# A change to a kernel

A Trainium2 kernel in Tile. Each change is traced through the code before it is run; then its result is given, and at the end why.

## The inputs

The reference program's inputs, by name, type and shape:

~~~text
L0_attn_x: float32 [16, 256, 128]
L0_attn_Wqkv: float32 [384, 128]
L0_attn_Wo: float32 [128, 128]
L0_attn_log_xi: float32 [16]
L0_attn_pi_gate_logit: float32 [16]
L0_attn_e_gate_logit: float32 [16]
L0_ffn_wg: float32 [128, 8]
L0_ffn_w_gate: float32 [8, 128, 512]
L0_ffn_w_down: float32 [8, 512, 128]
L1_attn_Wq: float32 [128, 128]
L1_attn_bq: float32 [128]
L1_attn_Wk: float32 [128, 128]
L1_attn_bk: float32 [128]
L1_attn_Wv: float32 [128, 128]
L1_attn_bv: float32 [128]
L1_attn_q_scale: float32 [8]
L1_attn_q_bias: float32 [8]
L1_attn_k_scale: float32 [8]
L1_attn_k_bias: float32 [8]
L1_attn_v_scale: float32 [8]
L1_attn_v_bias: float32 [8]
L1_attn_Wo: float32 [128, 128]
L1_attn_bo: float32 [128]
L1_ffn_W1: float32 [8, 128, 512]
L1_ffn_b1: float32 [8, 512]
L1_ffn_W2: float32 [8, 256, 128]
L1_ffn_b2: float32 [8, 128]
L1_ffn_Wr: float32 [128, 8]
L1_ffn_br: float32 [8]
~~~

## The kernel

This version passes the check below. Parts that the changes do not touch are left out, as marked.

~~~python
from contextlib import ExitStack
import math
import numpy as np
import concourse.bass as bass
import concourse.tile as tile
from concourse import mybir
from concourse._compat import with_exitstack
F32 = mybir.dt.float32
F32R = mybir.dt.float32r
BF = mybir.dt.bfloat16
I32 = mybir.dt.int32
AF = mybir.ActivationFunctionType
ALU = mybir.AluOpType
AX = mybir.AxisListType
PSUM = bass.MemoryType.PSUM
DRAM = bass.MemoryType.DRAM
T = 4096
NT = 32
D = 128
E = 8
CAP = 1024
NB = 16
S = 256
NT0 = 64
NT1 = 71
SQ8 = math.sqrt(8.0)
TWO_PI = 2.0 * math.pi
# ... lines 28 to 30 left out
RND = 12582912.0
GT = 8
LA = 14
FR = 84
TP = 3
@with_exitstack
def tile_macaron(ctx: ExitStack, tc: tile.TileContext, A, out, phases=("m0", "a0", "m0", "m1", "a1", "m1")):
    nc = tc.nc
    V, G, SC, PE, SY = nc.vector, nc.gpsimd, nc.scalar, nc.tensor, nc.sync
    cp = ctx.enter_context(tc.tile_pool(name="cp", bufs=1))
    dp = ctx.enter_context(tc.tile_pool(name="dp", bufs=1, space=DRAM))
    lp = ctx.enter_context(tc.tile_pool(name="lp", bufs=2))
    def const(name, shape, dt=F32):
        return cp.tile(shape, dt, tag=name, name=name)
    def load(name, shape=None, dt=F32):
        ap = A[name]
        t = const(name, list(shape or ap.shape), dt)
        SY.dma_start(t, ap)
        return t
    X = const("X", [128, NT, D])
    for g in range(4):
        SY.dma_start(X[:, 8 * g : 8 * g + 8, :], A["x"][g * 1024 : (g + 1) * 1024, :].rearrange("(t p) d -> p t d", p=128))
    ident = load("ident")
# ... lines 54 to 71 left out
    oneb = const("oneb", [128, 128], BF)
    G.memset(oneb, 1.0)
    XN = dp.tile([T, D], F32, tag="XN", name="XN")
    def pool(st, name, bufs, space=None, side=None):
        kw = {} if space is None else {"space": space}
        if side:
            kw["side"] = side
        return st.enter_context(tc.tile_pool(name=name, bufs=bufs, reuse_waits="tile", **kw))
    def ln_stats(pl, t0, n, shift, act):
        mv = pl.tile([128, n, 2], F32, tag="ln_mv", name="ln_mv")
        for i in range(n):
            st = pl.tile([128, 6], F32, tag="ln_st", name="ln_st")
            V.bn_stats(st, X[:, t0 + i, :])
            V.bn_aggr(mv[:, i, :], st)
        h = pl.tile([128, n], F32, tag="ln_h", name="ln_h")
        V.tensor_scalar(h, mv[:, :, 1], -0.5, -0.5e-5, ALU.mult, ALU.add)
        y = pl.tile([128, n], F32, tag="ln_r", name="ln_r")
# ... lines 89 to 91 left out
        else:
            ti = pl.tile([128, n], I32, tag="ln_i", name="ln_i")
            v = pl.tile([128, n], F32, tag="ln_v", name="ln_v")
# ... lines 95 to 97 left out
        a = pl.tile([128, n], F32, tag="ln_a", name="ln_a")
        for _ in range(1 if act else 3):
# ... lines 100 to 102 left out
        b = pl.tile([128, n], F32, tag="ln_b", name="ln_b")
        V.scalar_tensor_tensor(b, mv[:, :, 0], -1.0, y, ALU.mult, ALU.mult)
        if shift:
            V.tensor_scalar(b, b, shift, None, ALU.add)
        return y, b
    def ln_steps(pl, t0, n, shift):
        mv = pl.tile([128, n, 2], F32, tag="ln_mv", name="ln_mv")
        st = pl.tile([128, n, 6], F32, tag="ln_st", name="ln_st")
# ... lines 111 to 116 left out
        y = pl.tile([128, n], F32, tag="ln_r", name="ln_r")
        SC.activation(y, mv[:, :, 1], AF.Ln, bias=eps5)
        h = pl.tile([128, n], F32, tag="ln_h", name="ln_h")
        V.tensor_scalar(h, mv[:, :, 1], -0.5, -0.5e-5, ALU.mult, ALU.add)
        yield 1
        SC.activation(y, y, AF.Exp, scale=-0.5)
        yield 1
        a = pl.tile([128, n], F32, tag="ln_a", name="ln_a")
# ... lines 125 to 130 left out
        b = pl.tile([128, n], F32, tag="ln_b", name="ln_b")
        V.scalar_tensor_tensor(b, mv[:, :, 0], -1.0, y, ALU.mult, ALU.mult)
        yield 1
        if shift:
            V.tensor_scalar(b, b, shift, None, ALU.add)
            yield 1
        return y, b
    def drain(g):
        while True:
            try:
                next(g)
            except StopIteration as e:
                return e.value
    class Routing:
        def __init__(self, layer):
            self.layer = layer
            self.W = W0 if layer == 0 else W1
            self.nt = NT0 if layer == 0 else NT1
            self.LG = const("LG", [128, NT, E])
            self.MK = const("MK", [128, 2, NT, E], BF)
# ... lines 151 to 156 left out
            self.fidx = const("fidx", [128, 2, NT], I32)
            self.gidx = const("gidx", [128, NT1], I32)
            self.sidx = const("sidx", [128, NT1], I32)
            self.PI = const("PI", [128, 2, 2, NT0])
            self.eid = const("eid", [1, NT1], I32) if layer == 1 else None
        def r1(self, t0, n, pp, wk, act):
            sh = 1.0 / D if self.layer == 1 else 0.0
            r, b = (yield from ln_steps(wk, t0, n, sh)) if act else ln_stats(lp, t0, n, sh, act)
            xn = wk.tile([128, n, D], F32, tag="rxn", name="rxn")
            for i in range(n):
# ... lines 167 to 169 left out
            tp = pp.tile([128, n * 128], F32, tag="mx", name="rtp")
            for i in range(n):
                PE.transpose(tp[:, i * 128 : (i + 1) * 128], xn[:, i, :], ident)
            yield 1
            xT = wk.tile([128, n * 128], F32, tag="rxT", name="rxT")
            SC.activation(xT, tp, AF.Copy)
            yield TP
            pl = pp.tile([128, n, E], F32, tag="mx", name="rpl")
            for i in range(n):
                PE.matmul(pl[:, i, :], lhsT=xT[:, i * 128 : (i + 1) * 128], rhs=self.W["wr"], start=True, stop=True)
            yield 1
            SC.activation(self.LG[:, t0 : t0 + n, :], pl, AF.Copy)
            yield 1
        def r2(self, g, pp, wk):
            t = slice(g * GT, (g + 1) * GT)
            lg, MK, WW, MM = self.LG[:, t, :], self.MK[:, :, t, :], self.WW[:, :, t], self.MM[:, :, t]
            def be(a):
                return a.rearrange("p (t o) -> p t o", o=1).to_broadcast([128, GT, E])
            dsc = desc.rearrange("p (o e) -> p o e", o=1).to_broadcast([128, GT, E])
            eq = wk.tile([128, GT, E], F32, tag="eq", name="eq")
# ... lines 190 to 203 left out
            lc = pp.tile([128, 2, GT, E], F32, tag="mx", name="rlc")
            PE.matmul(lc, lhsT=trib, rhs=MK, start=True, stop=False)
            old, new = self.CS[g % 2], self.CS[1 - g % 2]
            if g:
                PE.matmul(lc, lhsT=oneb, rhs=old.rearrange("p c (o e) -> p c o e", o=1).to_broadcast([128, 2, GT, E]), start=False, stop=False)
            for i in range(GT - 1):
                PE.matmul(lc[:, :, i + 1 :, :], lhsT=oneb, rhs=MK[:, :, i : i + 1, :].to_broadcast([128, 2, GT - 1 - i, E]),
                          start=False, stop=i == GT - 2)
            ct = wk.tile([128, 2, E], F32, tag="ct", name="ct")
            yield 1
# ... lines 214 to 220 left out
            lm = wk.tile([128, 2, GT, E], F32, tag="lm", name="lm")
# ... lines 222 to 225 left out
            if self.layer == 0:
# ... lines 227 to 230 left out
                V.tensor_tensor(sl[:, 0], sl[:, 0], self.LO[:, 0, t], ALU.add)
                V.tensor_tensor(sl[:, 1], sl[:, 1], self.LO[:, 1, t], ALU.subtract)
                ov = wk.tile([128, 2, GT], F32, tag="ov", name="ov")
                V.tensor_scalar(ov, self.LO[:, :, t], float(CAP), 65536.0, ALU.is_ge, ALU.mult)
# ... lines 235 to 239 left out
        def slots(self, sl, c, t0, pp, wk):
            nt = self.nt
            k = wk.tile([128, GT], F32, tag="sk", name="sk")
            kb = wk.tile([128, GT], BF, tag="skb", name="skb")
            wb = wk.tile([128, GT], BF, tag="swb", name="swb")
# ... lines 245 to 251 left out
            def be(a, n):
                return a.rearrange("p (o t) -> p o t", o=1).to_broadcast([128, n, GT])
            oh = wk.tile([128, 128, GT], BF, tag="oh", name="oh")
            V.tensor_tensor(oh, iotx, be(wb, 128), ALU.is_equal)
            yield 1
            kv = wk.tile([128, 3, nt, GT], BF, tag="kv", name="kv")
            V.tensor_tensor(kv[:, 2], iotx[:, :nt, :], be(kb, nt), ALU.is_equal)
            yield 1
            V.tensor_tensor(kv[:, 0], kv[:, 2], be((tval0 if self.layer == 0 else tval1)[:, c, t0 : t0 + GT], nt), ALU.mult)
            SC.activation(kv[:, 1], kv[:, 2], AF.Copy, scale=pidx)
            yield 1
            ps = pp.tile([128, 2, nt], F32, tag="mx", name="rpi")
            for i in range(GT):
                PE.matmul(ps, lhsT=oh[:, :, i], rhs=kv[:, 0:2, :, i], start=i == 0, stop=i == GT - 1)
            if self.layer == 0:
                acc = self.PI[:, c]
                first = t0 == 0
            else:
                acc = self.PI.rearrange("p a b n -> p (a b n)")[:, : 2 * nt].rearrange("p (a n) -> p a n", a=2)
                first = t0 == 0 and c == 0
            yield 1
            if first:
                V.tensor_copy(acc, ps)
            else:
                V.tensor_tensor(acc, acc, ps, ALU.add)
            yield 1
            return acc
        def fin1(self, pp, wk):
            nt = self.nt
            tt = pp.tile([128, 2, E], F32, tag="mx", name="rtt")
            PE.matmul(tt, lhsT=oneb, rhs=self.cs, start=True, stop=True)
            def f32(tag, shape, pl=lp):
                return pl.tile(shape, F32, tag="f" + tag, name=tag, bufs=1)
            if self.layer == 0:
# ... lines 286 to 290 left out
                pa = f32("pa", [128, 2, nt])
                V.tensor_tensor(pa, self.PI[:, 0], self.PI[:, 1], ALU.subtract)
                V.tensor_tensor(pa, pa, sel.rearrange("p (o n) -> p o n", o=1).to_broadcast([128, 2, nt]), ALU.mult)
                V.tensor_tensor(pa, pa, self.PI[:, 1], ALU.add)
# ... lines 295 to 299 left out
            else:
# ... lines 301 to 313 left out
                bs = f32("bs", [128, 2, E])
                V.tensor_tensor(bs[:, 0], cu, te, ALU.subtract)
                V.tensor_scalar(bs[:, 0], bs[:, 0], 128.0, None, ALU.mult)
                V.tensor_tensor(bs[:, 1], bs[:, 0], n1, ALU.add)
# ... lines 318 to 331 left out
                V.tensor_copy(self.gidx[:, :nt], tk)
                cmp = f32("cmp", [1, NT1, E], wk)
                V.tensor_tensor(cmp, cu[0:1, :].rearrange("p (o e) -> p o e", o=1).to_broadcast([1, NT1, E]),
                                iot[0:1, :NT1].rearrange("p (t o) -> p t o", o=1).to_broadcast([1, NT1, E]), ALU.is_le)
                ef = f32("ef", [1, NT1])
                V.tensor_reduce(ef, cmp, AX.X, ALU.add)
                V.tensor_scalar(ef, ef, float(E - 1), None, ALU.min)
                V.tensor_copy(self.eid, ef)
                self.left = (pi, tk)
        def fin2(self):
            nt = self.nt
            def f32(tag, shape):
                return lp.tile(shape, F32, tag="f" + tag, name=tag, bufs=1)
            if self.layer == 0:
                n1, sel, pa, tk = self.left
                em = f32("em", [128, nt])
                V.tensor_scalar(em, pa[:, 0], 0.0, 65536.0, ALU.is_equal, ALU.mult)
                V.tensor_tensor(tk, tk, em, ALU.add)
                V.scalar_tensor_tensor(tk, sel, -float(T), tk, ALU.mult, ALU.add)
                V.tensor_scalar(tk, tk, float(T), None, ALU.add)
                V.tensor_copy(self.sidx[:, :nt], tk)
                t2 = f32("t2", [128, NT, E])
                V.tensor_tensor(t2, self.MK[:, 1], n1.rearrange("p (o e) -> p o e", o=1).to_broadcast([128, NT, E]), ALU.mult)
                u = f32("u", [128, 2, NT])
                V.tensor_reduce(u[:, 1], t2, AX.X, ALU.add)
                V.tensor_copy(u[:, 0], self.LO[:, 0])
                V.tensor_tensor(u[:, 1], u[:, 1], self.LO[:, 1], ALU.add)
                kp = f32("kp", [128, 2, NT])
                V.tensor_scalar(kp, u, float(CAP), None, ALU.is_lt)
                self.gates()
                V.tensor_tensor(self.gk, self.gk, kp, ALU.mult)
                V.tensor_scalar(u, self.SL, 0.0, float(E * CAP - 1), ALU.max, ALU.min)
                V.tensor_copy(self.fidx, u)
            else:
                pi, tk = self.left
                em = f32("em", [128, nt])
                V.tensor_scalar(em, pi[:, 0], 0.0, 65536.0, ALU.is_equal, ALU.mult)
                V.tensor_tensor(tk, tk, em, ALU.add)
                V.tensor_scalar(em, pi[:, 0], 0.0, float(T), ALU.is_lt, ALU.mult)
                V.tensor_tensor(tk, tk, em, ALU.add)
                V.tensor_copy(self.sidx[:, :nt], tk)
                self.gates()
                V.tensor_copy(self.fidx, self.SL)
        def gates(self):
            dd = lp.tile([128, NT], F32, tag="dd", name="dd", bufs=1)
            V.tensor_tensor(dd, self.MM[:, 1], self.MM[:, 0], ALU.subtract)
            SC.activation(dd, dd, AF.Tanh, scale=0.5)
            V.tensor_scalar(self.gk[:, 0], dd, -0.25, 0.25, ALU.mult, ALU.add)
            V.tensor_scalar(self.gk[:, 1], dd, 0.25, 0.25, ALU.mult, ALU.add)
        def alone(self, comb):
            with ExitStack() as st:
                pp = pool(st, "rps", 6, PSUM)
                wk = pool(st, "rwk", 2)
                for g in range(NT // GT):
                    for s in range(GT // 4):
                        t0 = g * GT + 4 * s
                        for i in range(4):
                            comb(t0 + i, wk)
                        drain(self.r1(t0, 4, pp, wk, False))
                    drain(self.r2(g, pp, wk))
                self.fin1(pp, wk)
        def last(self):
            with ExitStack() as st:
                pp = pool(st, "fps", 4, PSUM)
                wk = pool(st, "fwk", 2)
                self.fin1(pp, wk)
    def experts(R, scatter, prep=None):
        layer, W = R.layer, R.W
        dst = W["Y"] if scatter else W["EO"]
        key = f"rows{len(groups)}"
        groups.append(key)
        rows = []
        with ExitStack() as st:
            ps = pool(st, "eps", 1, PSUM)
            wk = pool(st, "ewk", 2)
            def emit_rows(eo, j0, n):
                if not scatter:
                    SY.dma_start(dst[j0 * 128 : (j0 + n) * 128, :].rearrange("(t p) d -> p t d", p=128), eo[:, :n, :])
                    return
                for i in range(n):
                    ins = G.indirect_dma_start(out=dst, out_offset=bass.IndirectOffsetOnAxis(ap=R.sidx[:, j0 + i : j0 + i + 1], axis=0),
                                               in_=eo[:, i, :], in_offset=None, bounds_check=2 * T - 1, oob_is_err=False).ins
                    if rows:
                        tc.declare_no_dep(ins, group=key, reason="the rows of two slots are never the same")
                    tc.add_to_no_dep_group(key, ins)
                    rows.append(ins)
            def gather(gx, j0, n):
                for i in range(n):
                    G.indirect_dma_start(out=gx[:, i, :], out_offset=None, in_=XN,
                                         in_offset=bass.IndirectOffsetOnAxis(ap=R.gidx[:, j0 + i : j0 + i + 1], axis=0))
            first = True
            if layer == 0:
                for q in range(NT0 // 4):
                    e = q // 2
                    gx = wk.tile([128, 4, D], F32, tag="gx", name="gx", bufs=3)
                    gather(gx, 4 * q, 4)
                    tp = ps.tile([128, 512], F32, tag="tp", name="tp", bufs=2)
                    for i in range(4):
                        PE.transpose(tp[:, i * 128 : (i + 1) * 128], gx[:, i, :], ident)
                    xh = wk.tile([128, 512], F32R, tag="xh", name="xh")
                    SC.activation(xh, tp, AF.Copy)
                    xl = wk.tile([128, 512], F32R, tag="xl", name="xl")
                    V.tensor_tensor(xl, tp, xh.bitcast(F32), ALU.subtract)
                    hs = []
                    for f in range(4):
                        ph = ps.tile([128, 512], F32, tag="ph", name="ph", bufs=3)
                        wh = W["gh"][:, e, f * 128 : (f + 1) * 128]
                        wl = W["gl"][:, e, f * 128 : (f + 1) * 128]
                        PE.matmul(ph, lhsT=wh, rhs=xh, start=True, stop=False)
                        PE.matmul(ph, lhsT=wl, rhs=xh, start=False, stop=False)
                        PE.matmul(ph, lhsT=wh, rhs=xl, start=False, stop=True)
                        ge = wk.tile([128, 512], F32, tag="ge", name="ge")
                        SC.activation(ge, ph, AF.Gelu)
                        hh = wk.tile([128, 512], F32R, tag="hh", name="hh", bufs=5)
                        V.tensor_copy(hh, ge)
                        hl = wk.tile([128, 512], F32R, tag="hl", name="hl", bufs=5)
                        V.tensor_tensor(hl, ge, hh.bitcast(F32), ALU.subtract)
                        hs.append((hh, hl))
                    if first:
                        R.fin2()
                        first = False
                    if prep is not None and q % 2 == 1:
                        prep(q // 2, ps, wk)
                    po = ps.tile([128, 512], F32, tag="po", name="po")
                    for f in range(4):
                        hh, hl = hs[f]
                        PE.matmul(po, lhsT=W["dh"][:, e, f, :], rhs=hh, start=f == 0, stop=False)
                        PE.matmul(po, lhsT=W["dl"][:, e, f, :], rhs=hh, start=False, stop=False)
                        PE.matmul(po, lhsT=W["dh"][:, e, f, :], rhs=hl, start=False, stop=f == 3)
                    oT = wk.tile([128, 512], F32, tag="oT", name="oT")
                    SC.activation(oT, po, AF.Copy)
                    tq = ps.tile([128, 4, D], F32, tag="tq", name="tq", bufs=2)
                    for i in range(4):
                        PE.transpose(tq[:, i, :], oT[:, i * 128 : (i + 1) * 128], ident)
                    eo = wk.tile([128, 4, D], F32, tag="eo", name="eo")
                    SC.activation(eo, tq, AF.Copy)
                    emit_rows(eo, 4 * q, 4)
            else:
                lastmm = []
                for j0 in range(0, NT1, 2):
                    n = min(2, NT1 - j0)
                    gx = wk.tile([128, 2, D], F32, tag="gx", name="gx", bufs=4)
                    gather(gx, j0, n)
                    tp = ps.tile([128, 256], F32, tag="tp", name="tp", bufs=2)
                    for i in range(n):
                        PE.transpose(tp[:, i * 128 : (i + 1) * 128], gx[:, i, :], ident)
                    xh = wk.tile([128, 256], F32R, tag="xh", name="xh")
                    SC.activation(xh[:, : n * 128], tp[:, : n * 128], AF.Copy)
                    xl = wk.tile([128, 256], F32R, tag="xl", name="xl")
                    V.tensor_tensor(xl[:, : n * 128], tp[:, : n * 128], xh.bitcast(F32)[:, : n * 128], ALU.subtract)
                    eo = wk.tile([128, 2, D], F32, tag="eo", name="eo", bufs=3)
                    for i in range(n):
                        j = j0 + i
                        if len(lastmm) >= 3:
                            with tc.issue_after(lastmm[-3]):
                                r = PE.value_load(R.eid[0:1, j : j + 1], min_val=0, max_val=E - 1)
                        else:
                            r = PE.value_load(R.eid[0:1, j : j + 1], min_val=0, max_val=E - 1)
                        ph = ps.tile([128, 512], F32, tag="ph", name="ph", bufs=3)
                        xs = slice(i * 128, (i + 1) * 128)
                        PE.matmul(ph, lhsT=xh[:, xs], rhs=W["w1h"][:, bass.ds(r, 1), :], start=True, stop=False)
                        PE.matmul(ph, lhsT=xh[:, xs], rhs=W["w1l"][:, bass.ds(r, 1), :], start=False, stop=False)
                        PE.matmul(ph, lhsT=xl[:, xs], rhs=W["w1h"][:, bass.ds(r, 1), :], start=False, stop=True)
                        sa = wk.tile([128, 256], F32, tag="sa", name="sa")
                        SC.activation(sa, ph[:, 0:256], AF.Silu)
                        ac = wk.tile([128, 256], F32, tag="ac", name="ac")
                        V.tensor_tensor(ac, ph[:, 256:512], sa, ALU.mult)
                        ta = ps.tile([128, 256], F32, tag="ta", name="ta")
                        for f in range(2):
                            PE.transpose(ta[:, f * 128 : (f + 1) * 128], ac[:, f * 128 : (f + 1) * 128], ident)
                        aT = wk.tile([128, 256], F32, tag="aT", name="aT")
                        SC.activation(aT, ta, AF.Copy)
                        po = ps.tile([128, D], F32, tag="po", name="po", bufs=2)
                        for f in range(2):
                            PE.matmul(po, lhsT=aT[:, f * 128 : (f + 1) * 128], rhs=W["w2"][:, bass.ds(r, 1), f, :], start=f == 0, stop=False)
                        lastmm.append(PE.matmul(po, lhsT=oneb[0:3, :], rhs=W["b2"][:, bass.ds(r, 1), :], start=False, stop=True).ins)
                        V.tensor_copy(eo[:, i, :], po)
                    if first:
                        R.fin2()
                        first = False
                    emit_rows(eo, j0, n)
        gk, fidx = R.gk, R.fidx
        class Gather:
            def fetch(self, t, pl):
                rw = pl.tile([128, 2, D], F32, tag="rw", name="rw", bufs=4)
                for c in range(2):
                    G.indirect_dma_start(out=rw[:, c, :], out_offset=None, in_=dst, in_offset=bass.IndirectOffsetOnAxis(ap=fidx[:, c, t : t + 1], axis=0))
                return rw
            def add(self, t, c, rw, pool):
                if pool:
                    G.tensor_scalar(rw[:, c, :], rw[:, c, :], gk[:, c, t : t + 1], 0.0, ALU.mult, ALU.add)
                    G.tensor_tensor(X[:, t, :], X[:, t, :], rw[:, c, :], ALU.add)
                else:
                    V.scalar_tensor_tensor(X[:, t, :], rw[:, c, :], gk[:, c, t : t + 1], X[:, t, :], ALU.mult, ALU.add)
        held = {}
        def combine_scatter(t, pl):
            if t % 4 == 0:
                y = pl.tile([128, 2, 4, D], F32, tag="yl", name="yl")
                for c in range(2):
                    ld = SY.dma_start(y[:, c], dst[c * T + t * 128 : c * T + (t + 4) * 128, :].rearrange("(t p) d -> p t d", p=128)).ins
                    for i in rows:
                        tc.add_manual_dep(ld, i.name, mybir.DependencyInfo(mybir.DependencyClass.Sync, mybir.DependencyReason.DATA), reason="rows")
                held["y"] = y
            for c in range(2):
                V.scalar_tensor_tensor(X[:, t, :], held["y"][:, c, t % 4, :], gk[:, c, t : t + 1], X[:, t, :], ALU.mult, ALU.add)
        return combine_scatter if scatter else Gather()
    Y = dp.tile([2 * T, D], F32, tag="Y", name="Y")
    W0 = {"Y": Y, "EO": dp.tile([NT0 * 128, D], F32, tag="EO0", name="EO0")}
    W1 = {"Y": Y, "EO": dp.tile([NT1 * 128, D], F32, tag="EO1", name="EO1")}
    AT = {}
    def prep_consts():
        trif = lp.tile([128, 128], F32, tag="cm", name="trif", bufs=1)
        SY.dma_start(trif, A["tri"])
        V.tensor_copy(trib, trif)
    def prep_w0(w0p):
        for nm in ("gh", "gl"):
            W0[nm] = w0p.tile([128, E, 512], F32R, tag=nm, name=nm)
        for nm in ("dh", "dl"):
            W0[nm] = w0p.tile([128, E, 4, D], F32R, tag=nm, name=nm)
        with ExitStack() as st:
            sp = pool(st, "sw0", 4)
            z = sp.tile([128, 1024], F32, tag="zero", name="zero", bufs=1)
            for e in range(E):
                s = sp.tile([128, 1024], F32, tag="ws0", name="ws0")
                SY.dma_start(s[:, :512], A["w_gate"][:, e, :])
                SY.dma_start(s[:, 512:], A["w_down"][:, e, :])
                for hi, lo, src in ((W0["gh"][:, e, :], W0["gl"][:, e, :], s[:, :512]),
                                    (W0["dh"][:, e].rearrange("p a b -> p (a b)"), W0["dl"][:, e].rearrange("p a b -> p (a b)"), s[:, 512:])):
                    SC.activation(hi, src, AF.Copy)
                    G.tensor_tensor(lo, src, hi.bitcast(F32), ALU.subtract)
            G.memset(z, 0.0)
            for k in range(8):
                SY.dma_start(Y[k * 1024 : (k + 1) * 1024, :].rearrange("(p t) d -> p (t d)", p=128), z)
    def prep_w1_small():
        W1["wr"] = const("wr1", [128, E])
        W1["b2"] = const("b2p", [3, E, D], BF)
        with ExitStack() as st:
            pp, sp = pool(st, "pw1", 2, PSUM), pool(st, "sw1", 1)
            G.memset(om, 1.0 / 128.0)
            w = sp.tile([128, E], F32, tag="wrr", name="wrr")
            SY.dma_start(w, A["Wr"])
            bb = sp.tile([128, E], F32, tag="brr", name="brr")
            SY.dma_start(bb, A["br"].to_broadcast([128, E]))
            p = pp.tile([128, E], F32, tag="p", name="p")
            PE.matmul(p, lhsT=om, rhs=w, start=True, stop=True)
            V.tensor_tensor(w, w, bb, ALU.add)
            V.tensor_tensor(W1["wr"], w, p, ALU.subtract)
            split3(sp, W1["b2"].rearrange("p e d -> p (e d)"), A["b2"], E * D)
    def open_w1(w1p):
        W1["w2"] = w1p.tile([128, E, 2, D], F32, tag="w2", name="w2")
        SY.dma_start(W1["w2"], A["W2"])
        for nm in ("w1h", "w1l"):
            W1[nm] = w1p.tile([128, E, 512], F32R, tag=nm, name=nm)
    def prep_w1(e, pp, sp):
        w = sp.tile([128, 512], F32, tag="w1w", name="w1w")
        SY.dma_start(w, A["W1"][:, e, :])
        bb = sp.tile([128, 512], F32, tag="w1b", name="w1b")
        SY.dma_start(bb, A["b1"][:, e, :].to_broadcast([128, 512]))
        p = pp.tile([128, 512], F32, tag="tp", name="w1p", bufs=2)
        PE.matmul(p, lhsT=om, rhs=w, start=True, stop=True)
        V.tensor_tensor(w, w, bb, ALU.add)
        V.tensor_tensor(w, w, p, ALU.subtract)
        SC.activation(W1["w1h"][:, e, :], w, AF.Copy)
        V.tensor_tensor(W1["w1l"][:, e, :], w, W1["w1h"][:, e, :].bitcast(F32), ALU.subtract)
    def split3(sp, dst, src, n):
        sel = sp.tile([3, 3], F32, tag="sel3", name="sel3")
        SY.dma_start(sel, A["sel3"])
        b = sp.tile([3, n], F32, tag="s3b", name="s3b")
        SY.dma_start(b, src.to_broadcast([3, n]))
        acc = sp.tile([3, n], F32, tag="s3a", name="s3a")
        q = sp.tile([3, n], BF, tag="s3q", name="s3q")
        for k in range(3):
# ... lines 604 to 608 left out
            if k < 2:
                V.tensor_tensor(b, b, q, ALU.subtract)
        V.tensor_copy(dst, acc)
    def prep_attn(kind):
        if "sel" not in AT:
            AT["sel"] = load("xsel")
        AT[f"ED{kind}"] = [dp.tile([2, 128, 4, S], F32R, tag=f"ED{kind}{i}", name=f"ED{kind}{i}") for i in range(2)]
        if "EM" not in AT:
            AT["EM"] = [dp.tile([16, S], F32R, tag=f"EM{i}", name=f"EM{i}") for i in range(2)]
        prep_a0() if kind == 0 else prep_a1()
    def prep_a0():
# ... lines 620 to 623 left out
        with tc.tile_pool(name="pa0", bufs=1, reuse_waits="tile") as sp:
            col = sp.tile([128, 8], F32, tag="col", name="col")
            SY.dma_start(col, A["hcol"])
            sg = sp.tile([128, 2], F32, tag="sg", name="sg")
            SC.activation(sg, col[:, 1:3], AF.Sigmoid)
            th = sp.tile([128, S], F32, tag="th", name="th")
            SY.dma_start(th, A["thb"])
            V.tensor_scalar(th, th, sg[:, 0:1], None, ALU.mult)
            for dst, sh in ((sin, 0.0), (cos, 0.25)):
                k = sp.tile([128, S], F32, tag="k", name="k")
# ... lines 634 to 636 left out
                r = sp.tile([128, S], F32, tag="r", name="r")
# ... lines 638 to 640 left out
                if sh:
                    V.tensor_scalar(r, r, math.pi / 2, None, ALU.add)
                V.tensor_scalar(r, r, 3.1415925, -3.1415925, ALU.min, ALU.max)
                SC.activation(dst, r, AF.Sin)
            V.tensor_scalar(sin, sin, col[:, 3:4], None, ALU.mult)
            c = sp.tile([128, 1], F32, tag="c", name="c")
            xi = sp.tile([128, 1], F32, tag="xi", name="xi")
# ... lines 648 to 653 left out
            pos = sp.tile([128, S], F32, tag="pos", name="pos")
            SY.dma_start(pos, A["pos"])
            cj = sp.tile([128, S], F32, tag="cj", name="cj")
            V.tensor_scalar(cj, pos, c, None, ALU.mult)
            hi = sp.tile([128, S], F32R, tag="hi", name="hi")
            V.tensor_copy(hi, cj)
            V.tensor_tensor(cj, cj, hi.bitcast(F32), ALU.subtract)
            se = AT["sel"]
            for k, (a0, a1, a2) in enumerate(((3, 4, 5), (0, 1, 2))):
                e = sp.tile([128, S], F32, tag="e", name="e")
                V.tensor_scalar(e, hi.bitcast(F32), se[:, a1 : a1 + 1], se[:, a0 : a0 + 1], ALU.mult, ALU.add)
                er = sp.tile([128, S], F32R, tag=f"er{k}", name=f"er{k}")
# ... lines 666 to 668 left out
        cm = lp.tile([128, 256], F32, tag="cm", name="cm", bufs=1)
# ... lines 670 to 672 left out
    def prep_a1():
# ... lines 674 to 677 left out
        with tc.tile_pool(name="pa1", bufs=1, reuse_waits="tile") as sp, tc.tile_pool(name="pp1", bufs=1, space=PSUM, reuse_waits="tile") as pp:
            for n in ("wq1", "wk1", "wv1"):
                w = AT[n].rearrange("p (h d) -> p h d", d=8)
                m = sp.tile([128, 16], F32, tag="m", name="m")
                V.tensor_reduce(m, w, AX.X, ALU.add)
                V.tensor_scalar(m, m, 0.125, None, ALU.mult)
                V.tensor_tensor(w, w, m.rearrange("p (h o) -> p h o", o=1).to_broadcast([128, 16, 8]), ALU.subtract)
            b3 = sp.tile([1, 48, 8], F32, tag="b3", name="b3")
            SY.dma_start(b3.rearrange("p h d -> p (h d)"), A["bqkv"])
            m = sp.tile([1, 48], F32, tag="mb", name="mb")
            V.tensor_reduce(m, b3, AX.X, ALU.add)
            V.tensor_scalar(m, m, 0.125, None, ALU.mult)
            V.tensor_tensor(b3, b3, m.rearrange("p (h o) -> p h o", o=1).to_broadcast([1, 48, 8]), ALU.subtract)
            bd = dp.tile([1, 512], F32, tag="bd", name="bd")
            SY.dma_start(bd[:, :384], b3.rearrange("p h d -> p (h d)"))
            split3(sp, AT["b3"], bd[:, :384], 384)
            vsb = sp.tile([128, 2], F32, tag="vsb", name="vsb")
            SY.dma_start(vsb, A["vsb"])
            p = pp.tile([1, 128], F32, tag="pb", name="pb")
            PE.matmul(p, lhsT=vsb[:, 1:2], rhs=AT["wo1"], start=True, stop=True)
            bo = sp.tile([1, 128], F32, tag="bo", name="bo")
            SY.dma_start(bo, A["bo"])
# ... lines 700 to 704 left out
            for k, a0 in enumerate((7, 6)):
                er = sp.tile([128, S], F32R, tag=f"er{k}", name=f"er{k}")
# ... lines 707 to 709 left out
    def attn(kind, combine, R):
        causal = kind == 0
        ED, EM = AT[f"ED{kind}"], AT["EM"]
        PW = 384 if causal else 512
        NV, NQ = 3, 3
        st = ExitStack()
        ps = pool(st, "aps", 7, PSUM)
        pl = pool(st, "apl", 1, PSUM)
        mxp = ps
        wk = pool(st, "awk", 1)
        w2 = pool(st, "aw2", 2)
        Va = [wk.tile([128, 2, 544], F32, tag=f"Va{i}", name=f"Va{i}") for i in range(NV)]
        def values(va):
            return va.rearrange("p i (u c) -> p (i u) c", u=2)[:, :, :256].rearrange("p a (h c) -> p a h c", c=32)
        QZ = [wk.tile([128, 4, 2, S], F32R, tag=f"QZ{i}", name=f"QZ{i}") for i in range(NQ)]
        for i in range(NV):
# ... lines 726 to 730 left out
        def mx(shape, name):
            return mxp.tile(shape, F32, tag="mx", name=name)
        def front(b):
            B, t0 = bs[b], 2 * b
            if combine is not None:
                rows = [combine.fetch(t0 + i, w2) for i in range(2)]
                yield 5
                for c in range(2):
                    for i in range(2):
                        combine.add(t0 + i, c, rows[i], c == 1 and not causal)
                    yield 1
            while clock[0] < 16 * b - 71:
                yield 1
            r, bb = yield from ln_steps(w2, t0, 2, 0.0)
            xn = wk.tile([128, 2, D], F32, tag="xn", name="xn")
            for i in range(2):
# ... lines 747 to 750 left out
            yield TP
            tp = mx([128, S], "tp")
            for i in range(2):
                PE.transpose(tp[:, i * 128 : (i + 1) * 128], xn[:, i, :], ident)
            yield 1
            xT = w2.tile([128, S], F32, tag="xT", name="xT", bufs=3)
            SC.activation(xT, tp, AF.Copy)
            yield TP
            while clock[0] < 16 * b - 54:
                yield 1
            p = mx([128, 2, S], "pqk")
            q = wk.tile([128, 2, S], F32, tag="q", name="q")
            q1 = wk.tile([128, 2, S], F32, tag="q1", name="q1")
            q2 = wk.tile([128, 2, S], F32, tag="q2", name="q2")
            def qk(p, c, w):
                PE.matmul(p[:, c, :], lhsT=AT[w], rhs=xT, start=True, stop=kind == 0)
                if kind == 1:
                    PE.matmul(p[:, c, :], lhsT=AT["b3"][:, c * 128 : (c + 1) * 128], rhs=oneb[0:3, 0:1].to_broadcast([3, S]), start=False, stop=True)
            qk(p, 0, f"wq{kind}")
            yield 1
# ... lines 771 to 784 left out
            else:
                SC.activation(q, p, AF.Copy)
                yield 1
                SC.activation(q1, q, AF.Square)
                yield TP
                pv = mx([128, 2, S], "pv")
                PE.matmul(pv, lhsT=AT["bm"], rhs=q1, start=True, stop=True)
                yield 1
                SC.activation(q2, pv, AF.Ln, bias=eps6)
# ... lines 794 to 798 left out
                for c, nm in enumerate("qk"):
                    G.tensor_scalar(q[:, c, :], q[:, c, :], AT[nm + "s"], AT[nm + "b"], ALU.mult, ALU.add)
            gens.append([0, fv(b, xT)])
            yield 2
            hl = wk.tile([128, 2, 2, S], F32R, tag="hl", name="hl")
            h2 = hl.bitcast(F32)
            SC.activation(hl[:, 0], q, AF.Copy)
            yield 1
            ed = ED[b % 2].bitcast(F32)
            SY.dma_start(ed[:, :, 0, :].rearrange("c p t -> p c t"), h2[:, 0])
            SY.dma_start(ed[1, :, 2, :], h2[:, 0, 1])
            G.tensor_tensor(hl[:, 1], q, h2[:, 0], ALU.subtract)
            yield 2
            SY.dma_start(ed[0, :, 1:3, :], h2[:, :, 0])
# ... lines 813 to 818 left out
            kt = wk.tile([128, 4, S], F32R, tag="kT", name="kT", bufs=3)
            for j in range(4):
                rows = slice(32 * j, 32 * j + 32)
                SY.dma_start(qz[rows, :, j % 2, :].bitcast(F32), er[0][rows])
            SY.dma_start(kt.bitcast(F32), er[1])
            B["qT"], B["kT"] = qz, kt
        def fv(b, xT):
# ... lines 826 to 829 left out
            for i in range(2):
                PE.matmul(p[:, i, :], lhsT=xT[:, i * 128 : (i + 1) * 128], rhs=AT[f"wv{kind}"], start=True, stop=kind == 0)
                if kind == 1:
                    PE.matmul(p[:, i, :], lhsT=oneb[0:3, :], rhs=AT["b3"][:, 256:384], start=False, stop=True)
            yield 1
            o, src = values(va)[:, :, :, 0:8], p.rearrange("p i (u h d) -> p (i u) h d", u=2, d=8)
            if kind == 0:
                SC.activation(o, src, AF.Copy)
                return
            vs = wk.tile([128, 32, 8], F32, tag="vs", name="vs")
            vv = wk.tile([128, 32, 8], F32, tag="vv", name="vv")
            SC.activation(vv, p.rearrange("p i (h d) -> p (i h) d", d=8), AF.Copy)
            src = vv.rearrange("p (a h) d -> p a h d", a=4)
            yield 1
            SC.activation(vs, vv, AF.Square)
            yield 1
            vr = w2.tile([128, 32], F32, tag="vr", name="vr")
# ... lines 847 to 853 left out
        def pass_a(b, k):
            hg, v = divmod(k, 2)
            B = bs[b]
            QT, KT = B["qT"], B["kT"]
            if k == 0:
                B["MX"] = w2.tile([128, 2, 16], F32, tag="MX", name="MX")
                if causal:
                    B["M3"] = w2.tile([128, 16, 3], F32, tag="M3", name="M3")
            sa = [ps.tile([128, 512], F32, tag="mx", name="sa") for _ in range(2)]
            for blk in range(2):
                for u in range(2):
                    rows = slice(64 * u, 64 * u + 64)
                    if causal:
                        qs, n = (128, 256) if blk == 0 else (0, 128)
                        PE.matmul(sa[u][:, 256 * blk : 256 * blk + n], lhsT=QT[rows, hg, v, qs : qs + 128], rhs=KT[rows, hg, :n],
                                  start=blk == 0, stop=False)
                    else:
                        PE.matmul(sa[u][:, 256 * blk : 256 * blk + 256], lhsT=QT[rows, hg, v, 128 * blk : 128 * blk + 128],
                                  rhs=KT[rows, hg, :], start=True, stop=True)
            if causal:
                for u in range(2):
                    PE.matmul(sa[u][:, 128:384], lhsT=idb, rhs=AT["cmb"], start=False, stop=True)
            def red(u):
                h = 8 * u + 4 * v + hg
                if causal:
                    V.tensor_reduce(B["M3"][:, h, :], sa[u][:, :384].rearrange("p (b k) -> p b k", k=128), AX.X, ALU.max)
                else:
                    V.tensor_reduce(B["MX"][:, :, h], sa[u].rearrange("p (b k) -> p b k", k=256), AX.X, ALU.max)
            return red
        def maxima(b):
            B = bs[b]
            QT, MX = B["qT"], B.pop("MX")
# ... lines 886 to 894 left out
            ng = w2.tile([16, S], F32R, tag="ng", name="ng")
# ... lines 896 to 902 left out
        def pass_b(b, k):
            hg, v = divmod(k, 2)
            B = bs[b]
            QT, KT = B["qT"], B["kT"]
            sb = [ps.tile([128, 512], F32, tag="mx", name="sb") for _ in range(2)]
# ... lines 908 to 913 left out
            pr = wk.tile([128, 2, PW], F32, tag="P", name="pr", bufs=6)
            B[hg, v] = pr
            def ex(u):
                SC.activation(pr[:, u, :], sb[u][:, :PW], AF.Exp, scale=1.0 / SQ8)
                if causal and u == 1:
                    for kt in range(2):
                        w = pr[:, :, 256 * kt : 256 * kt + 128]
                        G.affine_select(w, w, pattern=[[0, 2], [1, 128]], compare_op=ALU.is_ge, fill=0.0, base=0, channel_multiplier=-1)
            return ex
        def av(b, hg, kt):
            B, va = bs[b], Va[b % NV]
            g2, u = divmod(hg, 2)
            if hg == 0 and kt == 0:
                B["po"] = pl.tile([128, 2, S], F32, tag="po", name="po")
# ... lines 928 to 936 left out
        def evac(b, g2):
            B = bs[b]
            if g2 == 0:
                B["oT"] = wk.tile([128, 2, S], F32, tag="oT", name="oT")
            SC.activation(B["oT"][:, g2, :], B["po"][:, g2], AF.Copy)
        def back(b):
# ... lines 943 to 950 left out
            rc = w2.tile([128, 32], F32, tag="rc", name="rc")
            V.reciprocal(rc, pv[:, :, 8])
            on = wk.tile([128, 32, 8], F32, tag="on", name="on")
# ... lines 954 to 960 left out
            oN = wk.tile([128, S], F32, tag="oN", name="oN")
# ... lines 962 to 1029 left out
    pend, R = nothing, None
    n0 = sum(p == "m0" for p in phases)
    ready = set()
    def get_ready(ph):
        if ph in ready:
            return
        ready.add(ph)
        if ph == "m0":
            prep_w0(w0p)
        elif ph == "m1":
            prep_w1_small()
        else:
            prep_attn(int(ph[1]))
    def w1_all():
        open_w1(pool(w1st, "w1p", 1))
        with ExitStack() as st:
            pp, sp = pool(st, "ppw", 1, PSUM), pool(st, "spw", 2)
            for e in range(E):
                prep_w1(e, pp, sp)
    for i, ph in enumerate(phases):
        nxt = phases[i + 1] if i + 1 < len(phases) else ""
        if ph[0] == "m":
# ... lines 1052 to 1054 left out
            if R is None:
                R = Routing(layer)
# ... lines 1057 to 1073 left out
            R = None
        else:
            get_ready(ph)
            R = None
            if nxt[:1] == "m":
                get_ready(nxt)
                R = Routing(int(nxt[1]))
# ... lines 1081 to 1090 left out
def prep(inputs):
# ... lines 1092 to 1096 left out
    d["iota"] = np.tile(np.arange(128, dtype=f), (128, 1))
    d["pidx"] = np.arange(128, dtype=f)[:, None]
    d["desc"] = np.tile(8 - np.arange(8, dtype=f), (128, 1))
# ... lines 1100 to 1102 left out
    d["tval"] = np.tile(np.stack([np.stack([tv, tv]), np.stack([tv, -tv])]), (128, 1, 1, 1))
# ... lines 1104 to 1131 left out
    d["pos"] = np.tile(pos, (128, 1))
    e8 = p % 8
    xs = np.zeros((128, 8), f)
# ... lines 1135 to 1155 left out
_INS = ["x", "ident", "iota", "pidx", "desc", "tri", "rank", "tval", "sel3", "wg", "w_gate", "w_down", "W1", "b1", "W2", "b2", "Wr", "br",
        "wq0", "wqs0", "wk0", "wks0", "wv0", "wo0", "hcol", "thb", "pos", "xsel", "cmask",
        "wq1", "wk1", "wv1", "wo1", "qs", "qb", "ks", "kb", "bqkv", "bo", "vsb", "bm"]
def kernel(**inputs):
# ... lines 1160 to 1164 left out
    for name in _INS:
        arrays[f"in_{name}_dram"] = d[name]
        A[name] = nc.dram_tensor(f"in_{name}_dram", d[name].shape, mybir.dt.from_np(d[name].dtype), kind="ExternalInput").ap()
    out = nc.dram_tensor("out_0_dram", (T, D), F32, kind="ExternalOutput").ap()
# ... lines 1169 to 1173 left out
~~~

## The check

Each version is built for the chip and then run in the instruction-level simulator with its race detector on. The run must end, and the outputs must be finite and agree with the reference within bounds. A version can fail by a data race, a semaphore race, a deadlock, NaN or inf, wrong values, a read of memory that it has not written, or a refusal by the build. The simulator fills memory that was never written with NaN and refuses most reads of bytes that still belong to an earlier tile. Tile gives a tile its slot at its first write; tiles of one tag take their slots in the order in which the code first writes them, while other ready work may be reordered; a deadlock over slots is found when the kernel is built.

## Change 1, to the kernel above

~~~diff
--- before.py
+++ after.py
@@ -467,49 +467,80 @@
                     SC.activation(eo, tq, AF.Copy)
                     emit_rows(eo, 4 * q, 4)
             else:
-                lastmm = []
-                for j0 in range(0, NT1, 2):
-                    n = min(2, NT1 - j0)
-                    gx = wk.tile([128, 2, D], F32, tag="gx", name="gx", bufs=4)
-                    gather(gx, j0, n)
-                    tp = ps.tile([128, 256], F32, tag="tp", name="tp", bufs=2)
-                    for i in range(n):
-                        PE.transpose(tp[:, i * 128 : (i + 1) * 128], gx[:, i, :], ident)
-                    xh = wk.tile([128, 256], F32R, tag="xh", name="xh")
-                    SC.activation(xh[:, : n * 128], tp[:, : n * 128], AF.Copy)
-                    xl = wk.tile([128, 256], F32R, tag="xl", name="xl")
-                    V.tensor_tensor(xl[:, : n * 128], tp[:, : n * 128], xh.bitcast(F32)[:, : n * 128], ALU.subtract)
-                    eo = wk.tile([128, 2, D], F32, tag="eo", name="eo", bufs=3)
-                    for i in range(n):
-                        j = j0 + i
-                        if len(lastmm) >= 3:
-                            with tc.issue_after(lastmm[-3]):
-                                r = PE.value_load(R.eid[0:1, j : j + 1], min_val=0, max_val=E - 1)
-                        else:
-                            r = PE.value_load(R.eid[0:1, j : j + 1], min_val=0, max_val=E - 1)
+                with tc.manual_schedule():
+                    NP = (NT1 + 1) // 2
+                    st1 = [dict() for _ in range(NP)]
+                    def tiles(p):
+                        return range(min(2, NT1 - 2 * p))
+                    def fetch(p):
+                        gx = wk.tile([128, 2, D], F32, tag="gx", name="gx", bufs=6)
+                        gather(gx, 2 * p, len(tiles(p)))
+                        st1[p]["gx"] = gx
+                    def turn(p):
+                        gx, w = st1[p].pop("gx"), 128 * len(tiles(p))
+                        tp = ps.tile([128, 256], F32, tag="tp", name="tp", bufs=2)
+                        for i in tiles(p):
+                            PE.transpose(tp[:, i * 128 : (i + 1) * 128], gx[:, i, :], ident)
+                        xh = wk.tile([128, 256], F32R, tag="xh", name="xh")
+                        SC.activation(xh[:, :w], tp[:, :w], AF.Copy)
+                        xl = wk.tile([128, 256], F32R, tag="xl", name="xl")
+                        V.tensor_tensor(xl[:, :w], tp[:, :w], xh.bitcast(F32)[:, :w], ALU.subtract)
+                        st1[p]["x"] = xh, xl
+                        st1[p]["act"] = []
+                    def up(p, i):
+                        xh, xl = st1[p]["x"]
+                        xs = slice(i * 128, (i + 1) * 128)
+                        r = PE.value_load(R.eid[0:1, 2 * p + i : 2 * p + i + 1], min_val=0, max_val=E - 1)
                         ph = ps.tile([128, 512], F32, tag="ph", name="ph", bufs=3)
-                        xs = slice(i * 128, (i + 1) * 128)
-                        PE.matmul(ph, lhsT=xh[:, xs], rhs=W["w1h"][:, bass.ds(r, 1), :], start=True, stop=False)
-                        PE.matmul(ph, lhsT=xh[:, xs], rhs=W["w1l"][:, bass.ds(r, 1), :], start=False, stop=False)
-                        PE.matmul(ph, lhsT=xl[:, xs], rhs=W["w1h"][:, bass.ds(r, 1), :], start=False, stop=True)
+                        wh, wl = W["w1h"][:, bass.ds(r, 1), :], W["w1l"][:, bass.ds(r, 1), :]
+                        PE.matmul(ph, lhsT=xh[:, xs], rhs=wh, start=True, stop=False)
+                        PE.matmul(ph, lhsT=xh[:, xs], rhs=wl, start=False, stop=False)
+                        PE.matmul(ph, lhsT=xl[:, xs], rhs=wh, start=False, stop=True)
                         sa = wk.tile([128, 256], F32, tag="sa", name="sa")
                         SC.activation(sa, ph[:, 0:256], AF.Silu)
-                        ac = wk.tile([128, 256], F32, tag="ac", name="ac")
+                        ac = wk.tile([128, 256], F32, tag="ac", name="ac", bufs=4)
                         V.tensor_tensor(ac, ph[:, 256:512], sa, ALU.mult)
+                        st1[p]["act"].append((ac, r))
+                    def across(p, i):
+                        ac, r = st1[p]["act"][i]
                         ta = ps.tile([128, 256], F32, tag="ta", name="ta")
                         for f in range(2):
                             PE.transpose(ta[:, f * 128 : (f + 1) * 128], ac[:, f * 128 : (f + 1) * 128], ident)
-                        aT = wk.tile([128, 256], F32, tag="aT", name="aT")
-                        SC.activation(aT, ta, AF.Copy)
-                        po = ps.tile([128, D], F32, tag="po", name="po", bufs=2)
-                        for f in range(2):
-                            PE.matmul(po, lhsT=aT[:, f * 128 : (f + 1) * 128], rhs=W["w2"][:, bass.ds(r, 1), f, :], start=f == 0, stop=False)
-                        lastmm.append(PE.matmul(po, lhsT=oneb[0:3, :], rhs=W["b2"][:, bass.ds(r, 1), :], start=False, stop=True).ins)
-                        V.tensor_copy(eo[:, i, :], po)
-                    if first:
-                        R.fin2()
-                        first = False
-                    emit_rows(eo, j0, n)
+                        aT = wk.tile([128, 2, 128], F32, tag="aT", name="aT", bufs=4)
+                        SC.activation(aT.rearrange("p f t -> p (f t)"), ta, AF.Copy)
+                        st1[p]["act"][i] = aT, r
+                    def down(p):
+                        n = len(tiles(p))
+                        po = ps.tile([128, 2, D], F32, tag="po", name="po", bufs=2)
+                        for i in tiles(p):
+                            ac, r = st1[p]["act"][i]
+                            for f in range(2):
+                                PE.matmul(po[:, i, :], lhsT=ac[:, f, :], rhs=W["w2"][:, bass.ds(r, 1), f, :], start=f == 0, stop=False)
+                            PE.matmul(po[:, i, :], lhsT=oneb[0:3, :], rhs=W["b2"][:, bass.ds(r, 1), :], start=False, stop=True)
+                        eo = wk.tile([128, 2, D], F32, tag="eo", name="eo", bufs=3)
+                        SC.activation(eo[:, :n, :], po[:, :n, :], AF.Copy)
+                        emit_rows(eo, 2 * p, n)
+                    for p in range(4):
+                        fetch(p)
+                    turn(0)
+                    for p in range(NP + 1):
+                        if p + 4 < NP:
+                            fetch(p + 4)
+                        if p < NP:
+                            up(p, 0)
+                        if p:
+                            for i in tiles(p - 1)[1:]:
+                                across(p - 1, i)
+                        if p + 1 < NP:
+                            turn(p + 1)
+                        if p < NP and len(tiles(p)) > 1:
+                            up(p, 1)
+                        if p < NP:
+                            across(p, 0)
+                        if p:
+                            down(p - 1)
+                        if p == 1:
+                            R.fin2()
         gk, fidx = R.gk, R.fidx
         class Gather:
             def fetch(self, t, pl):
~~~

### Trace

1. Hunks, in order.
   - One hunk replaces layer 1's loop in `experts` with `with tc.manual_schedule():` and the functions `fetch`, `turn`, `up`, `across`, `down`.
   - SBUF tags: `gx` 4 to 6 slots, `ac` 2 to 4, `aT` 2 to 4 and now `[128, 2, 128]`. `xh`, `xl`, `sa` and `eo` keep their counts.
   - PSUM tags: `tp` 2, `ph` 3, `ta` 1, `po` 2; `po` becomes `[128, 2, D]`.
   - The `issue_after` edges and `lastmm` go. The copy of `po` moves from VectorE to ScalarE.
   - `R.fin2()` moves from before the first `emit_rows` to the end of trip `p == 1`.

2. PSUM space. `po` is 2*128*4 = 1024 bytes, one padded bank. Banks: 2 + 3 + 1 + 2 = 8, exactly the eight that exist. The old tags held the same eight, since the smaller `po` was padded too. This closes on the sum.

3. SBUF space. `gx` adds 2 slots of 1 KiB, `ac` 2 of 1 KiB, `aT` 2 of 1 KiB: 6 KiB per partition. The full total cannot be formed, because `__init__` and the phase driver are partly left out. Nothing printed suggests the limit is near.

4. Do the two groups in one `po` bank destroy each other? In `down`, tile i=0 runs f=0 (`start=f == 0`), f=1, then the `b2` matmul with `stop=True`; only then does i=1 start. The Trainium skill's PSUM page says a starting matmul clears the bank's written bits but not its data. Row block 0 is already complete and receives no further addition. Block 1 occupies other columns and begins with its own start. No partial sum is lost.

5. Trips by hand. NP = 36.
   - Before the loop: `fetch(0..3)`, `turn(0)`.
   - p=0: `fetch(4)`, `up(0,0)`, `turn(1)`, `up(0,1)`, `across(0,0)`.
   - p=1: `fetch(5)`, `up(1,0)`, `across(0,1)`, `turn(2)`, `up(1,1)`, `across(1,0)`, `down(0)`, then `fin2`.
   - p=20: `fetch(24)`, `up(20,0)`, `across(19,1)`, `turn(21)`, `up(20,1)`, `across(20,0)`, `down(19)`.
   - p=35: `tiles(35)` is `range(1)`. `up(35,0)`, `across(34,1)`, `across(35,0)`, `down(34)`.
   - p=36: `tiles(35)[1:]` is empty, then `down(35)` with n=1.
   All 71 tiles pass once through each stage, and `turn` sets `"act"` before any `up` appends to it.

6. Can a slot wait close a cycle? `fetch(24)` reuses the slot of `gx(18)`, whose readers are the transposes of `turn(18)` at p=17. `turn(21)` reuses the slot of `xh(19)`, last read by `up(19,1)` one trip earlier. `aT` holds (19,0), (19,1), (20,0) before `down(19)`: three of four. `ac` holds at most two unread tiles. `ta` is copied out in the same `across`, and `po(19)` takes the bank freed by the copy of `po(17)`. Every awaited reader comes earlier in the written order, so no cycle appears.

7. Operands. `ac[:, f, :]` in `down` is really `aT`, because `across` stored `st1[p]["act"][i] = aT, r`. It is `[128, 128]` fp32 against `w2`'s 128 columns, output `po[:, i, :]` of 128 fp32. ScalarE may read PSUM and write `eo`. For n=1 only `po[:, :1, :]` is read, and that part was written. The rearranged `aT` receives `ta`'s 256 columns in the same order.

8. Registers. `r` now lives from `up(p,i)` to `down(p)` in the next trip: at most four values at once. The removed `issue_after` kept value loads from running far ahead; the written order now limits them. The register count is not given, so this stays a small risk of refusal.

9. What did the old place of `R.fin2()` provide? Layer 1's `fin2` contains `V.tensor_copy(self.sidx[:, :nt], tk)`, the only printed write of `sidx`. The old first trip ran `R.fin2()` and then `emit_rows(eo, j0, n)`. In the new p=1 trip, `down(p - 1)` ends with `emit_rows(eo, 2 * p, n)` for pair 0, and `if p == 1: R.fin2()` stands after it.

10. Does `emit_rows` read `sidx`? With `scatter` true it issues `G.indirect_dma_start` with `ap=R.sidx[:, j0 + i : j0 + i + 1]`, so pair 0 reads columns 0 and 1. With `scatter` false it only stores to `EO` and returns.

11. Is layer 1 ever run with `scatter`? The calls to `experts` are left out. The printed code provides for it: `dst = W["Y"] if scatter else W["EO"]`, `W1 = {"Y": Y, ...}`, and layer 1's `fin2` computes the masked token rows of `sidx`, whose only printed reader is the scatter. The last phase `m1` is followed by no attention phase that would fetch through `Gather`, so it is the natural user. This is likely, not shown.

12. In such a phase, who wrote columns 0 and 1 before that read? `self.sidx = const("sidx", [128, NT1], I32)` makes a new tile for each `Routing`. `fin1` writes `self.gidx` and `self.eid` and leaves `(pi, tk)` in `self.left`; the printed lines write no `sidx` there. Tile tracks dependencies in the order written, so a read written before `fin2`'s copy gets no edge from it; it is the copy that has to wait for the read. The tile has no writer at that read, and its one-slot tag holds an earlier `Routing`'s bytes or nothing. The read is premature on every schedule.

13. Other products of `fin2`. `gk` and `fidx` are read only by the combines after `experts` returns, so moving `fin2` to p=1 leaves them ordered. `eid` and `gidx` come from `fin1`. Only `sidx` breaks.

14. Weighing. Slots, banks, shapes and trip counts close. The fault that would be met first is pair 0's scatter taking its row indices from a `sidx` tile not yet written. It would precede any wrong value in `Y`. The doubt is the unseen `scatter` argument; were it false for layer 1, the riskiest access would be the shared `po` bank, closed by step 4. The forecast is a read of unwritten or earlier-tile memory.

Verdict before the run: it reads memory that it has not written, or goes out of bounds (chance of passing: 22 in 100).

### Result

The version read memory that it had not written, or went out of bounds.

~~~text
RuntimeError: Attempt to read data for sbuf tensor sidx_13306 (id: 2097) accessed memory that's potentially conflicting with
  - sidx_9995 (line 44, id: 1548)
~~~

## Trying a fix

Steps 9 and 12 found this. `sidx_13306` (id 2097) is the still unwritten index tile; `sidx_9995` (id 1548) is an earlier tile of that one-slot tag, and line 44 is the allocation in `const`. `R.fin2()` must precede `down(0)`.

~~~diff
--- before.py
+++ after.py
@@ -538,8 +538,8 @@
                         if p < NP:
                             across(p, 0)
+                        if p == 1:
+                            R.fin2()
                         if p:
                             down(p - 1)
-                        if p == 1:
-                            R.fin2()
         gk, fidx = R.gk, R.fidx
         class Gather:
~~~

The copy into `sidx` is now written before pair 0's scatter, so the scatter waits for it; later pairs read the same written tile. No tile or bank is added. `fin2` needs values from routing, and nothing from `down(0)`, so no cycle should arise. The remaining risk is a second fault behind the first, in the longer-lived registers or the manual order over the shared slots. Chance of passing: 87 in 100.

The patched version passed the check.

The pass confirms that the early scatter was the fault, and that layer 1 does scatter, which step 11 could only call likely. The patch cures the fault: the copy into `sidx` now precedes every read of it in the loop. The staging is kept; it gives up only the place of `fin2` behind `down(0)` in the manual order. The patched version was not run on a chip.

## Why change 1 failed

A tile's write must stand before its read in the written order, because Tile draws the wait for the data only from accesses written earlier. The rule comes from Tile's tracking of dependencies; the run bears it out. Before the change, the first trip called `R.fin2()` ahead of its `emit_rows`.

On a chip the scatter would likely take stale row indices and send rows to wrong places; not run.

The trace in hindsight. Steps 9, 10 and 12 decided it. Step 11 rested on left-out calls of `experts`; the message and the pass of the patched version, which only moves `fin2` ahead of `down`, settle that layer 1 scatters here.

Step 9's words "the only printed write of `sidx`" are too wide: the layer 0 branch of `fin2` prints the same copy. For layer 1 it is the only printed write, so the conclusion stands.

To carry over. When a change moves a call that writes a tile, find the first read that needs that write and check that the call stands before it in the written order.
